# A change to a kernel

A Trainium2 kernel in raw Bass. Each change is traced through the code before it is run; then its result is given, and at the end why.

## The inputs

From the reference program:

~~~python
kernel_name = 'mk_cond_resid_d2_seqx_r4_0ec575'
~~~

The reference program's inputs, by name, type and shape:

~~~text
x: float32 [64, 64, 1024]
itok_B_8_3872: int32 [64]
itok_B_0_7: int32 [64]
L0_cond_log_dt: float32 [64]
L0_cond_C: float32 [64, 64, 2]
L0_cond_log_A_real: float32 [64, 64]
L0_cond_A_imag: float32 [64, 64]
L0_cond_D: float32 [64]
L1_cond_W: float32 [1024, 1024]
L1_cond_Wr: float32 [8, 1024]
L1_cond_A: float32 [8, 16, 1024]
L1_cond_B: float32 [8, 1024, 16]
~~~

## The kernel

This version passes the check below. Parts that the changes do not touch are left out, as marked.

~~~python
import math
from contextlib import ExitStack
import concourse.bass as bass
from concourse import mybir
F32 = mybir.dt.float32
F32R = mybir.dt.float32r
I32 = mybir.dt.int32
U32 = mybir.dt.uint32
ALU = mybir.AluOpType
ACT = mybir.ActivationFunctionType
P = 128
SEQS, HEADS, LEN = 64, 64, 1024
MODES = 64
CH = LEN // P
PAIRS = HEADS // 2
EXPERTS, RANK = 8, 16
ER = EXPERTS * RANK
LANG_BIAS, SCALING = 5.0, 2.0
WCOLS = LEN + ER + EXPERTS
BANKS = [(0, 384), (384, 768), (768, WCOLS)]
BANK_ORDER = (2, 0, 1)
GATE = BANKS[2]
H0 = LEN - GATE[0]
L0 = H0 + ER
SPAN = P
POWERS = SPAN + 1
CARRIED = CH - 1
EVENS, ODDS = slice(0, CARRIED, 2), slice(1, CARRIED - 1, 2)
KPITCH = 2 * P
DUO = 4
DUOS = HEADS // DUO
MAGIC = 1.5 * 2.0 ** 23
LN2_HI, LN2_LO = 0.693359375, -2.12194440054690583e-4
TWO_PI = 6.283185
def cond_resid_kernel(nc, x, lengths, languages, log_dt, C, log_A_real, A_imag, D, W, Wr, A, B, out):
    kpad = nc.dram_tensor("kpad", (PAIRS, KPITCH, 2), F32, kind="Internal").ap()
    kpad_rows = nc.dram_tensor("kpad_rows", (DUO, KPITCH), F32, kind="Internal").ap()
    with ExitStack() as ctx:
        def sb(name, shape, dt=F32):
            return ctx.enter_context(nc.sbuf_tensor(name, shape, dt))
        def pb(name, shape):
            return ctx.enter_context(nc.psum_tensor(name, shape, F32))
        def sem(name):
            return ctx.enter_context(nc.semaphore(name))
# ... lines 45 to 52 left out
        rows = [sb(f"rows{s}", [P, LEN]) for s in range(2)]
        xt = [sb(f"xt{s}", [P, CH, P]) for s in range(2)]
        u_hi = [sb(f"u_hi{s}", [P, CH, P], F32R) for s in range(2)]
# ... lines 56 to 87 left out
        Z = sb("Z", [P, DUO, POWERS])
# ... lines 89 to 99 left out
        DT_RE, TURNS, CC_RE, CC_IM, A_RE, AA_RE, A_IM, AA_IM = range(8)
# ... lines 101 to 150 left out
        def par_psum(k):
            return pg[:, k * HEADS:(k + 2) * HEADS]
        W_, A_, WR_, B_ = range(4)
        TILE = [(A_, in_pm, 0), (W_, in_pc, 6), (W_, in_pm, 7), (WR_, in_pm2, 0), (W_, in_pm, 0), (W_, in_pc, 1),
                (W_, in_pm, 2), (W_, in_pc, 3), (W_, in_px, 4), (B_, in_pc, 0), (W_, in_px, 5)]
        WTILES = len(TILE)
        def w_tile(n):
            return [k for k, t in enumerate(TILE) if t[0] == W_ and t[2] == n][0]
        def tile_views(k, wide, narrow):
            what, place, n = TILE[k]
            if what == B_:
                return place, narrow[:, :].rearrange("e (c o) -> e c o", c=CH)
            if what == WR_:
                return (place[:, 0:CH * EXPERTS].rearrange("p (c e) -> p c e", c=CH),
                        wide[:, :, LEN + ER:WCOLS])
            c0 = LEN if what == A_ else n * P
            return place, wide[:, :, c0:c0 + P]
        rows_in = [sem(f"rows_in{s}") for s in range(2)]
        toe_in = [sem(f"toe_in{s}") for s in range(2)]
        result_dma = [sem(f"result_dma{s}") for s in range(2)]
        px_full = sem("px_full")
        xt_ready, uhi_ready, ulo_ready = sem("xt_ready"), sem("uhi_ready"), sem("ulo_ready")
# ... lines 173 to 175 left out
        v_full, v_copied, scan, swap_ready = sem("v_full"), sem("v_copied"), sem("scan"), sem("swap_ready")
        shi_ready, slo_ready = sem("shi_ready"), sem("slo_ready")
        near_done, conv_done, merged = sem("near_done"), sem("conv_done"), sem("merged")
        yhi_ready, ylo_ready = sem("yhi_ready"), sem("ylo_ready")
# ... lines 180 to 189 left out
        far_step, far_waved, far_magged, chunk_ready = sem("far_step"), sem("far_waved"), sem("far_magged"), sem("chunk_ready")
        gen_staged, scan_staged = sem("gen_staged"), sem("scan_staged")
        turn_ready, mag_ready = sem("turn_ready"), sem("mag_ready")
        angle_step, angle_ready = sem("angle_step"), sem("angle_ready")
        sin_ready, z_ready = sem("sin_ready"), sem("z_ready")
        z_half, z2_half, row_full = sem("z_half"), sem("z2_half"), sem("row_full")
        z_swapped, z2_ready = sem("z_swapped"), sem("z2_ready")
        k_ready, k_stored = sem("k_ready"), sem("k_stored")
        pad_stored = sem("pad_stored")
        block = ctx.enter_context(nc.Block())
        LOOPS = PAIRS // 2 - 2
        START = 16
        ROUTER = 9
        SCAN = 8
        SWAPS = 3
        DT_STEPS = 16
        A_STEPS = 24
        CC_STEPS = 48
        @block.sync
        def _(sp):
            sp.dma_start(logs[:, MODES:MODES + 1], log_dt.rearrange("(h a) -> h a", a=1)).then_inc(logs_in, 16)
            sp.dma_start(logs[:, 0:MODES], log_A_real).then_inc(logs_in, 16)
            sp.dma_start(a_im, A_imag).then_inc(par_in, 16)
            sp.dma_start(c_in, C).then_inc(par_in, 16)
            def load_rows(b, m):
                i, s = 2 * b + m, m % 2
                for h in range(2):
                    sp.dma_start(rows[s][h * SEQS:(h + 1) * SEQS, :],
                                 bass.AP(x.tensor, (2 * i + h) * LEN, [[HEADS * LEN, SEQS], [1, LEN]])
                                 ).then_inc(rows_in[s], 16)
            def load_w(n):
                sp.dma_start(w_rows[n], W[n * P:(n + 1) * P, :]).then_inc(w_in[n], 16)
            def store_kernel(b, m):
                i, s = 2 * b + m, m % 2
                sp.wait_ge(k_ready, i + 1)
                sp.dma_start(bass.AP(kpad.tensor, i * (2 * KPITCH), [[2, P], [1, 2]]), k_col[s][:, :]
                             ).then_inc(k_stored, 16)
            def load_toe(b, m, first=False):
                i, s = 2 * b + m, m % 2
                if not first:
                    sp.wait_ge(tlo_ready, i - 1)
                sp.wait_ge(k_stored, 16 * i + 16)
                sp.dma_start(toe[s][:, :, :], bass.AP(kpad.tensor, i * (2 * KPITCH) + 2, [[2, P], [2, P], [1, 2]])
                             ).then_inc(toe_in[s], 16)
            def store_row(j):
                sp.wait_ge(k_ready, j + 1)
                sp.dma_start(bass.AP(kpad_rows.tensor, j * (2 * KPITCH), [[KPITCH, 2], [1, P]]), k_row[j][:, :]
                             ).then_inc(k_stored, 16)
            def load_toe_rows(j):
                sp.wait_ge(k_stored, 16 * j + 16)
                sp.dma_start(toe_rows[j], bass.AP(kpad_rows.tensor, j * (2 * KPITCH) + 1, [[1, P], [KPITCH, 2], [1, P]])
                             ).then_inc(toe_in[j], 16)
            load_rows(0, 0)
            sp.dma_start(a_rows, A.rearrange("e r d -> (e r) d")).then_inc(a_in, 16)
            load_w(6)
            sp.dma_start(len_i[:, :], bass.AP(lengths.tensor, 0, [[0, P], [1, SEQS]])).then_inc(small_in, 16)
            for h in range(2):
                sp.dma_start(lang_i[h * SEQS:(h + 1) * SEQS, :],
# ... lines 248 to 253 left out
            sp.dma_start(d_col[:, :], D.rearrange("(h a) -> h a", a=1)).then_inc(d_in, 16)
            sp.dma_start(wr_rows[:, :], bass.AP(Wr.tensor, 0, [[P, CH], [LEN, EXPERTS], [1, P]])).then_inc(wr_in, 16)
            load_w(0)
            for f in range(2):
                sp.dma_start(b_rows[:, :, f * 4:(f + 1) * 4, :].rearrange("p e o r -> p e (o r)"),
                             B[:, f * 512:(f + 1) * 512, :].rearrange("e (p o) r -> p e (o r)", o=4)
                             ).then_inc(b_in, 16)
            sp.wait_ge(px_full, 1)
            load_w(1)
            sp.wait_ge(wt_full, 1)
# ... lines 264 to 267 left out
            sp.wait_ge(tables, 3)
            sp.dma_start(bass.AP(kpad.tensor, 2 * P, [[2 * KPITCH, PAIRS], [1, 2]]), k_first[:, :]).then_inc(pad_stored, 16)
            with nc.allow_non_contiguous_dma(reason="four samples"):
                sp.dma_start(bass.AP(kpad_rows.tensor, P, [[KPITCH, DUO], [1, 1]]), k_first[0:DUO, :]
# ... lines 272 to 278 left out
            load_toe_rows(1)
            sp.wait_ge(px_full, 2)
            load_w(5)
            sp.wait_ge(wt_full, w_tile(0) + 1)
            load_w(4)
            sp.wait_ge(wt_full, w_tile(1) + 1)
            load_rows(0, 2)
            sp.wait_ge(wt_full, w_tile(5) + 1)
            load_rows(0, 3)
            store_kernel(0, 2)
            load_toe(0, 2)
            sp.wait_ge(px_full, 3)
            load_rows(0, 4)
            sp.wait_ge(pm_free, 6)
            for h in range(2):
                sp.dma_start(bass.AP(out.tensor, h * LEN, [[HEADS * LEN, SEQS], [1, LEN]]),
                             result[0][h * SEQS:(h + 1) * SEQS, :]).then_inc(result_dma[0], 16)
            store_kernel(0, 3)
            load_toe(0, 3)
            def step(b, m, rows_left=True):
                if rows_left:
                    sp.wait_ge(px_full, 2 * b + m + 3)
                    load_rows(b, m + 4)
                store_kernel(b, m + 3)
                load_toe(b, m + 3)
            step(0, 1)
            with sp.Fori(1, LOOPS) as b:
                for m in range(2):
                    step(b, m)
            step(LOOPS, 0, rows_left=False)
            def store_last(j, heads):
                n = BANK_ORDER[j]
                c0, c1 = BANKS[n][0], min(BANKS[n][1], LEN)
                sp.wait_ge(pm_free, 3 * PAIRS + j + 1)
                for h in heads:
                    sp.dma_start(bass.AP(out.tensor, (HEADS - 2 + h) * LEN + c0, [[HEADS * LEN, SEQS], [1, c1 - c0]]),
                                 result[1][h * SEQS:(h + 1) * SEQS, c0:c1]).then_inc(result_dma[1], 16)
            store_last(0, range(2))
            store_last(1, range(2))
            store_last(2, range(1))
        @block.gpsimd
        def _(pool):
# ... lines 321 to 342 left out
            for o in range(8):
                vec.tensor_copy(b_sorted[:, o, :, :], b_rows[:, :, o, :]).then_inc(b_ready, 1)
            pool.wait_ge(xt_ready, 2)
            pool.wait_ge(uhi_ready, 2)
            pool.wait_ge(ulo_ready, 1)
            vec.tensor_tensor(u_lo[1][:, :, :], xt[1][:, :, :], u_hi[1][:, :, :].bitcast(F32), ALU.subtract
# ... lines 349 to 360 left out
            def stage_gen(g):
                vec.tensor_copy(gen_tab[:, :, :], tab[:, DT_RE:CC_IM + 1, bass.ds(g * DUO, DUO)]
                                ).then_inc(gen_staged, 1)
            def stage_scan(g):
                vec.tensor_copy(scan_tab[:, :, :], tab[:, A_RE:AA_IM + 1, bass.ds(g * DUO, DUO)]
                                ).then_inc(scan_staged, 1)
            pool.wait_ge(scan, SCAN * 2)
            stage_scan(1)
            with pool.Fori(1, LOOPS) as b:
                pool.wait_ge(z2_ready, b + 2)
                stage_gen(b + 2)
                pool.wait_ge(scan, SCAN * (2 * b + 2))
                stage_scan(b + 1)
            pool.wait_ge(scan, SCAN * (2 * LOOPS + 2))
            stage_scan(LOOPS + 1)
        def scan_scalar(k, j, h, staged):
            if staged:
                n = 2 * (j % 2) + h
                return scan_tab[:, k - A_RE, n:n + 1]
            return tab[:, k, 2 * j + h:2 * j + h + 1]
        def gen_scalar(k, g, h, staged):
            if staged:
                return gen_tab[:, k, h:h + 1]
            return tab[:, k, DUO * g + h:DUO * g + h + 1]
        @block.scalar
        def _(act):
            def weight(k):
                act.wait_ge(wt_full, k + 1)
                turned, hi = tile_views(k, w_hi, bt_hi)
                nc.scalar.activation(hi, turned, ACT.Copy).then_inc(whi_ready, 1)
            def copy_parameters(k, n):
                act.wait_ge(prm_full, n)
                nc.scalar.activation(tab[:, k:k + 2, :], par_psum(k).rearrange("p (k h) -> p k h", k=2), ACT.Copy
                                     ).then_inc(prm_ready, 1)
            def turns_of(g, staged, heads=range(DUO)):
                for h in heads:
                    ins = nc.scalar.activation(turn[:, h, :], pos[:, :], ACT.Identity, bias=phase[:, 0:1],
                                               scale=gen_scalar(TURNS, g, h, staged))
                if heads[-1] == DUO - 1:
                    ins.then_inc(turn_ready, 1)
            def magnitudes(g, staged, reused=False):
                if reused:
                    act.wait_ge(z_ready, g)
                for h in range(DUO):
                    ins = nc.scalar.activation(mag[:, h, :], pos[:, :], ACT.Exp,
                                               scale=gen_scalar(DT_RE, g, h, staged))
                ins.then_inc(mag_ready, 1)
            def waves(g):
                act.wait_ge(angle_ready, g + 1)
                nc.scalar.activation(angle[:, :, :], angle[:, :, :], ACT.Sin, scale=-TWO_PI).then_inc(sin_ready, 1)
            def swap_powers(g, heads=slice(0, DUO)):
                act.wait_ge(z_ready, g + 1)
                for out_half, in_half in (halves, halves[::-1]):
                    ins = nc.scalar.activation(z_swap[out_half, heads, :], Z[in_half, heads, 0:SPAN], ACT.Copy)
                return ins
            def turn_powers(g, staged):
                act.wait_ge(ct_full, 2 * g)
                for h in range(DUO):
                    ins = nc.scalar.activation(Z2[:, h, :], Z[:, h, 0:SPAN], ACT.Copy, scale=gen_scalar(CC_RE, g, h, staged))
                ins.then_inc(z_swapped, 1)
            def turn_second_powers():
                for h in (2, 3):
                    ins = nc.scalar.activation(Z2[:, h, :], Z[:, h, 0:SPAN], ACT.Copy, scale=gen_scalar(CC_RE, 0, h, False))
                ins.then_inc(z_swapped, 1)
            def kernel_row(j):
                act.wait_ge(row_full, j + 1)
                nc.scalar.activation(k_row[j][:, :], row_psum[:, j, :], ACT.Copy).then_inc(k_ready, 1)
            def split_rows(b, m, first=False):
                i, s = 2 * b + m, m % 2
                act.wait_ge(px_full, i + 1)
                if not first:
                    act.wait_ge(ylo_ready, i - 1)
                nc.scalar.activation(xt[s][:, :, :], px[:, :, :], ACT.Copy).then_inc(xt_ready, 1)
                if not first:
                    act.wait_ge(conv_done, i - 1)
                nc.scalar.activation(u_hi[s][:, :, :], px[:, :, :], ACT.Copy).then_inc(uhi_ready, 1)
            def split_toe(b, m, back=toe_back, first=False):
                i, s = 2 * b + m, m % 2
                act.wait_ge(toe_in[s], 16 * (b + m // 2) + 16)
                if not first:
                    act.wait_ge(near_done, i)
                nc.scalar.activation(t_hi[:, :, :], back[s], ACT.Copy).then_inc(thi_ready, 1)
            def split_obs(b, m, first=False):
                i, s = 2 * b + m, m % 2
                act.wait_ge(z_ready, b + m // 2 + 1)
                if not first:
                    act.wait_ge(conv_done, i - 1)
                nc.scalar.activation(zo_hi[s][:, :, :], z_back[s], ACT.Copy, scale=sigma[:, 0:1]
                                     ).then_inc(zhi_ready, 1)
            def split_ctr(b, m):
                act.wait_ge(ct_full, 2 * b + m + 1)
                nc.scalar.activation(c_hi[:, :, :], ct_psum, ACT.Copy).then_inc(chi_ready, 1)
            def swap_state(i, chunks, source):
                for out_half, in_half in (halves, halves[::-1]):
                    ins = nc.scalar.activation(swapped[out_half, :, chunks, :], source[in_half, :, chunks, :], ACT.Copy)
                return ins
            def copy_states(b, m, first=False):
                i = 2 * b + m
                act.wait_ge(v_full, i + 1)
                if not first:
                    act.wait_ge(slo_ready, i)
                nc.scalar.activation(state[:, :, EVENS, :], v_psum[:, :, EVENS, :], ACT.Copy)
                swap_state(i, slice(0, CARRIED - 1, 2), v_psum).then_inc(v_copied, 1)
            def swap_odd(b, m, n):
                i = 2 * b + m
                act.wait_ge(scan, SCAN * i + 2 * n + 2)
                swap_state(i, slice(2 * n + 1, 2 * n + 2), state).then_inc(swap_ready, 1)
            def split_states(b, m, first=False):
                i = 2 * b + m
                act.wait_ge(scan, SCAN * (i + 1))
                if not first:
                    act.wait_ge(conv_done, i)
                nc.scalar.activation(s_hi[:, :, :, :], state[:, :, :, :], ACT.Copy).then_inc(shi_ready, 1)
            def split_y(b, m):
                s = m % 2
                act.wait_ge(merged, 2 * b + m + 1)
                nc.scalar.activation(y_hi[s][:, :, :], xt[s][:, :, :], ACT.Copy).then_inc(yhi_ready, 1)
            def ratios(b, m):
                act.wait_ge(router, ROUTER * (2 * b + m) + 2)
                nc.scalar.activation(ratio[:, :], top[:, 0:1], ACT.Exp, scale=-1.0, bias=top[:, 1:2]
                                     ).then_inc(ratio_ready, 1)
            def split_gated(b, m):
                act.wait_ge(gt_full, 2 * b + m + 1)
                nc.scalar.activation(gt_hi[:, :], pg[:, 0:P], ACT.Copy).then_inc(gthi_ready, 1)
            def evacuate(b, m, j):
                i, s = 2 * b + m, m % 2
                n = BANK_ORDER[j]
                c0, c1 = BANKS[n][0], min(BANKS[n][1], LEN)
                if j == 0:
                    act.wait_ge(result_dma[s], START + 32 * (b + (m - s) // 2))
                act.wait_ge(proj_done, 3 * i + (j + 1))
                nc.scalar.activation(result[s][:, c0:c1], pm[:, n, 0:c1 - c0], ACT.Copy).then_inc(pm_free, 1)
            def store(b, m, c0=0, c1=LEN, heads=range(2)):
                i, s = 2 * b + m, m % 2
                act.wait_ge(pm_free, 3 * i + 6)
                for h in heads:
                    act.dma_start(bass.AP(out.tensor, (2 * i + h) * LEN + c0, [[HEADS * LEN, SEQS], [1, c1 - c0]]),
                                  result[s][h * SEQS:(h + 1) * SEQS, c0:c1]).then_inc(result_dma[s], 16)
            act.sem_inc(pm_free, 3)
            for s in range(2):
# ... lines 501 to 516 left out
            swap_powers(0, slice(0, 2)).then_inc(z_half, 1)
            act.wait_ge(px_full, 1)
            nc.scalar.activation(u_hi[0][:, :, :], px[:, :, :], ACT.Copy).then_inc(uhi_ready, 1)
            split_ctr(0, 0)
            act.wait_ge(ulo_ready, 1)
            nc.scalar.activation(xt[0][:, :, :], px[:, :, :], ACT.Copy).then_inc(xt_ready, 1)
            kernel_row(0)
            weight(0)
# ... lines 525 to 588 left out
            evacuate(0, 1, 0)
            evacuate(0, 1, 1)
            copy_states(0, 3)
            split_y(0, 2)
            nc.scalar.activation(warm[:, :], phase[:, 0:1], ACT.Exp)
            for n in range(3):
                swap_odd(0, 3, n)
            split_states(0, 3)
            def step(b, m, rows_left=True, kernels=True):
                split_toe(b, m + 1)
                if rows_left:
                    split_ctr(b, m + 2)
                    split_obs(b, m + 2)
                evacuate(b, m - 1, 2)
                if rows_left:
                    split_rows(b, m + 2)
                ratios(b, m)
                if kernels and m == 0:
                    act.wait_ge(gen_staged, b)
                    turns_of(None, True)
                if kernels and m == 1:
                    swap_powers(b + 2)
                store(b, m - 1)
                split_gated(b, m)
                if kernels and m == 0:
                    magnitudes(None, True)
                    waves(b + 2)
                if kernels and m == 1:
                    turn_powers(b + 2, True)
                for j in range(2):
                    evacuate(b, m, j)
                split_y(b, m + 1)
                if rows_left:
                    copy_states(b, m + 2)
                    if kernels and m == 0:
                        nc.scalar.activation(warm[:, :], phase[:, 0:1], ACT.Exp)
                    for n in range(3):
                        swap_odd(b, m + 2, n)
                    split_states(b, m + 2)
# ... lines 628 to 643 left out
        def _(dve):
            n_par = [0]
            def par_step(ins, behind=0):
                n_par[0] += 1
                ins.then_inc(par_dve, 1)
                dve.wait_ge(par_dve, n_par[0] - behind)
# ... lines 650 to 661 left out
            vec.tensor_scalar(phase[:, 2:4], phase[:, 0:2], TWO_PI, None, ALU.mult).then_inc(tables, 1)
            def angles(g, more=1):
                dve.wait_ge(turn_ready, g + 1)
                vec.tensor_scalar(angle[:, :, :], turn[:, :, :], MAGIC, None, ALU.add).then_inc(angle_step, 1)
                dve.wait_ge(angle_step, g + 1 + more)
                vec.scalar_tensor_tensor(out=angle[:, :, :], in0=angle[:, :, :], scalar=MAGIC, in1=turn[:, :, :],
                                         op0=ALU.subtract, op1=ALU.subtract).then_inc(angle_ready, 1)
            def powers(g, first=False):
                dve.wait_ge(sin_ready, g + 1)
                dve.wait_ge(mag_ready, g + 1)
                if not first:
                    dve.wait_ge(zlo_ready, 2 * g)
                    dve.wait_ge(z_swapped, g)
                vec.tensor_tensor(Z[:, :, :], angle[:, :, :], mag[:, :, :], ALU.mult).then_inc(z_ready, 1)
# ... lines 676 to 743 left out
            def far_turns():
                for f in range(2):
                    vec.tensor_scalar(far_turn[:, f, :], tab[:, TURNS, :], float(SPAN << f), None, ALU.mult
                                      ).then_inc(far_step, 1)
            def far_phases():
                dve.wait_ge(far_step, 2)
                for q in range(2):
                    vec.tensor_scalar(far_wave[:, q, :, :], far_turn[:, :, :], phase[:, q:q + 1], MAGIC, ALU.add, ALU.add
                                      ).then_inc(far_step, 1)
                dve.wait_ge(far_step, 4)
                vec.scalar_tensor_tensor(
                    out=far_wave[:, :, :, :].rearrange("p q f h -> p q (f h)"),
                    in0=far_wave[:, :, :, :].rearrange("p q f h -> p q (f h)"), scalar=MAGIC,
                    in1=far_turn[:, :, :].rearrange("p f h -> p (f h)").unsqueeze(1).to_broadcast([P, 2, 2 * HEADS]),
                    op0=ALU.subtract, op1=ALU.subtract).then_inc(far_step, 1)
            def low_weight(k):
                dve.wait_ge(whi_ready, k + 1)
                turned, hi = tile_views(k, w_hi, bt_hi)
                vec.tensor_tensor(tile_views(k, w_lo, bt_lo)[1], turned, hi.bitcast(F32), ALU.subtract
                                  ).then_inc(wlo_ready, 1)
            def split_rows(b, m, source=None):
                i, s = 2 * b + m, m % 2
                if source is None:
                    dve.wait_ge(xt_ready, i + 1)
                    source = xt[s]
                dve.wait_ge(uhi_ready, i + 1)
                vec.tensor_tensor(u_lo[s][:, :, :], source[:, :, :], u_hi[s][:, :, :].bitcast(F32), ALU.subtract
                                  ).then_inc(ulo_ready, 1)
            def split_toe(b, m, back=toe_back):
                dve.wait_ge(thi_ready, 2 * b + m + 1)
                vec.tensor_tensor(t_lo[:, :, :], back[m % 2], t_hi[:, :, :].bitcast(F32), ALU.subtract
                                  ).then_inc(tlo_ready, 1)
            def split_obs(b, m):
                s = m % 2
                dve.wait_ge(zhi_ready, 2 * b + m + 1)
                vec.scalar_tensor_tensor(out=zo_lo[s][:, :, :], in0=z_back[s], scalar=sigma[:, 0:1],
                                         in1=zo_hi[s][:, :, :].bitcast(F32), op0=ALU.mult, op1=ALU.subtract
                                         ).then_inc(zlo_ready, 1)
            def split_ctr(b, m, kernel=True):
                i, s = 2 * b + m, m % 2
                dve.wait_ge(chi_ready, i + 1)
                if kernel:
                    vec.reduce_sum(k_col[s][:, :], ct_psum[:, :, 0:MODES], axis=mybir.AxisListType.X).then_inc(k_ready, 1)
                vec.tensor_tensor(c_lo[:, :, :], ct_psum, c_hi[:, :, :].bitcast(F32), ALU.subtract
                                  ).then_inc(clo_ready, 1)
            def rotate_powers(g, staged):
                dve.wait_ge(z_swapped, g + 1)
                for h in range(DUO):
                    ins = vec.scalar_tensor_tensor(out=Z2[:, h, :], in0=z_swap[:, h, :],
                                                   scalar=gen_scalar(CC_IM, g, h, staged), in1=Z2[:, h, :],
                                                   op0=ALU.mult, op1=ALU.add)
                ins.then_inc(z2_ready, 1)
            def turn_first_powers():
                dve.wait_ge(prm_ready, 2)
                dve.wait_ge(z_ready, 1)
                for h in range(2):
                    ins = vec.tensor_scalar(Z2[:, h, :], Z[:, h, 0:SPAN], gen_scalar(CC_RE, 0, h, False), None, ALU.mult)
                ins.then_inc(z_half, 1)
            def rotate_first_powers(j):
                if j:
                    dve.wait_ge(z_swapped, 1)
                else:
                    dve.wait_ge(z_half, 2)
                for h in (2 * j, 2 * j + 1):
                    ins = vec.scalar_tensor_tensor(out=Z2[:, h, :], in0=z_swap[:, h, :],
                                                   scalar=gen_scalar(CC_IM, 0, h, False), in1=Z2[:, h, :],
                                                   op0=ALU.mult, op1=ALU.add)
                ins.then_inc((z2_half, z2_ready)[j], 1)
            def scan_states(b, m, staged=True):
                i = 2 * b + m
                start = SCAN * i
                def add(chunks, source, at, name, into=None):
                    for h in range(2):
                        ins = vec.scalar_tensor_tensor(
                            out=state[:, h, chunks, :], in0=source[:, h, at, :],
                            scalar=scan_scalar(name, m if staged else i, h, staged),
                            in1=(state if into is None else into)[:, h, chunks, :], op0=ALU.mult, op1=ALU.add)
                    ins.then_inc(scan, 1)
                dve.wait_ge(v_copied, i + 1)
                add(ODDS, state, slice(0, CARRIED - 1, 2), A_RE, into=v_psum)
                dve.wait_ge(scan, start + 1)
                add(ODDS, swapped, slice(0, CARRIED - 1, 2), A_IM)
                yield
                for n in range(2):
                    one, two = slice(2 * n + 1, 2 * n + 2), slice(2 * n + 3, 2 * n + 4)
                    dve.wait_ge(scan, start + 2 * n + 2)
                    add(two, state, one, AA_RE)
                    dve.wait_ge(scan, start + 2 * n + 3)
                    dve.wait_ge(swap_ready, SWAPS * i + n + 1)
                    add(two, swapped, one, AA_IM)
                    yield
                dve.wait_ge(scan, start + 6)
                add(slice(2, CARRIED, 2), state, ODDS, A_RE)
                dve.wait_ge(scan, start + 7)
                dve.wait_ge(swap_ready, SWAPS * i + 3)
                add(slice(2, CARRIED, 2), swapped, ODDS, A_IM)
                yield
            def split_states(b, m):
                i = 2 * b + m
                dve.wait_ge(shi_ready, i + 1)
                vec.tensor_tensor(s_lo[:, :, :, :], state[:, :, :, :], s_hi[:, :, :, :].bitcast(F32), ALU.subtract
                                  ).then_inc(slo_ready, 1)
            def hold():
                vec.tensor_copy(held[:, :], lang_f[:, :])
            def merge(b, m):
                i, s = 2 * b + m, m % 2
                dve.wait_ge(ulo_ready, i + 1)
                dve.wait_ge(conv_done, i + 1)
                hold()
                for h in range(2):
                    ins = vec.copy_predicated(xt[s][:, :, h * SEQS:(h + 1) * SEQS], valid[:, :, :], pc[:, h, :, :])
                ins.then_inc(merged, 1)
            def split_y(b, m):
                i, s = 2 * b + m, m % 2
                dve.wait_ge(yhi_ready, i + 1)
                vec.tensor_tensor(y_lo[s][:, :, :], xt[s][:, :, :], y_hi[s][:, :, :].bitcast(F32), ALU.subtract
                                  ).then_inc(ylo_ready, 1)
            def route(b, m):
                i = 2 * b + m
                gate = pm[:, 2, :]
                base = ROUTER * i
                dve.wait_ge(gate_done, i + 1)
                vec.tensor_tensor(logits[:, :], gate[:, L0:L0 + EXPERTS], bias[:, :], ALU.add).then_inc(router, 1)
                dve.wait_ge(router, base + 1)
                hold()
                vec.max(top[:, :], logits[:, :]).then_inc(router, 1)
                dve.wait_ge(router, base + 2)
                hold()
                vec.max_index(top_at[:, :], top[:, :], logits[:, :]).then_inc(router, 1)
                dve.wait_ge(router, base + 3)
                vec.tensor_copy(top_no[:, :], top_at[:, 0:2]).then_inc(router, 1)
                dve.wait_ge(ratio_ready, i + 1)
                vec.tensor_scalar(half_sum[:, :], ratio[:, :], 1.0 / SCALING, 1.0 / SCALING, ALU.mult, ALU.add
                                  ).then_inc(router, 1)
                dve.wait_ge(router, base + 5)
                vec.reciprocal(weight[:, 0:1], half_sum[:, :]).then_inc(router, 1)
                dve.wait_ge(router, base + 6)
                vec.tensor_tensor(weight[:, 1:2], weight[:, 0:1], ratio[:, :], ALU.mult).then_inc(router, 1)
                vec.tensor_scalar(gate1[:, :], expert_no[:, :], top_no[:, 0:1], weight[:, 0:1],
                                  ALU.is_equal, ALU.mult)
                dve.wait_ge(router, base + 7)
                vec.tensor_scalar(gate2[:, :], expert_no[:, :], top_no[:, 1:2], weight[:, 1:2],
                                  ALU.is_equal, ALU.mult).then_inc(router, 1)
                dve.wait_ge(router, base + 8)
                vec.tensor_tensor(gates[:, :], gate1[:, :], gate2[:, :], ALU.add).then_inc(router, 1)
                dve.wait_ge(router, base + 9)
                vec.tensor_tensor(gated[:, :, :], gate[:, H0:L0].rearrange("p (e r) -> p e r", e=EXPERTS),
                                  gates[:, :].unsqueeze(2).to_broadcast([P, EXPERTS, RANK]), ALU.mult
                                  ).then_inc(gated_ready, 1)
            def split_gated(b, m):
                dve.wait_ge(gthi_ready, 2 * b + m + 1)
                vec.tensor_tensor(gt_lo[:, :], pg[:, 0:P], gt_hi[:, :].bitcast(F32), ALU.subtract
                                  ).then_inc(gtlo_ready, 1)
# ... lines 897 to 927 left out
            dve.wait_ge(masks, 4)
            dve.wait_ge(xt_ready, 1)
            merge(0, 0)
            split_y(0, 0)
# ... lines 932 to 964 left out
            split_states(0, 2)
            split_toe(0, 2)
            powers(2)
            split_gated(0, 1)
            split_rows(0, 3)
            merge(0, 2)
            rotate_powers(2, False)
            scanning = scan_states(0, 3)
            next(scanning)
            split_y(0, 2)
            for _ in scanning:
                pass
            split_states(0, 3)
            def step(b, m, rows_left=True, kernels=True):
                split_toe(b, m + 1)
                if rows_left:
                    split_ctr(b, m + 2)
                    split_obs(b, m + 2)
                if kernels and m == 1:
                    powers(b + 2)
                route(b, m)
                if rows_left:
                    split_rows(b, m + 2)
                if kernels and m == 0:
                    angles(b + 2)
                split_gated(b, m)
                merge(b, m + 1)
                if kernels and m == 1:
                    rotate_powers(b + 2, True)
                split_y(b, m + 1)
                if rows_left:
                    dve.wait_ge(scan_staged, b + m // 2 + 1)
                    for _ in scan_states(b, m + 2):
                        pass
                    split_states(b, m + 2)
            with dve.Fori(1, LOOPS) as b:
                for m in range(2):
                    step(b, m)
            step(LOOPS, 0, kernels=False)
            step(LOOPS, 1, kernels=False)
            step(LOOPS + 1, 0, rows_left=False, kernels=False)
            route(LOOPS + 1, 1)
            split_gated(LOOPS + 1, 1)
        @block.tensor
        def _(pe):
            pe.wait_ge(ident_ready, 1)
            def turn_weight(k):
                what, place, n = TILE[k]
                loaded, staged = {W_: (w_in[n], w_rows[n]), A_: (a_in, a_rows), WR_: (wr_in, wr_rows),
                                  B_: (b_ready, b_sorted)}[what]
                pe.wait_ge(loaded, 8 if what == B_ else 16)
                before = [j for j in range(k) if TILE[j][1] is place]
                if before:
# ... lines 1018 to 1039 left out
            def keep_busy(place, n):
                for _ in range(n):
                    nc.tensor.transpose(place, ident[:, :], ident[:, :])
            def kernel_row(j):
                if j:
                    pe.wait_ge(k_ready, j)
                for h in range(2):
                    ins = nc.tensor.matmul(row_psum[:, j, :], pick[:, h, :], Z2[:, 2 * j + h, :], start=h == 0,
                                           stop=h == 1, skip_group_check=True)
                ins.then_inc(row_full, 1)
            def turn_parameters(k):
                for n in range(2):
                    ins = nc.tensor.transpose(par_psum(k)[:, n * HEADS:(n + 1) * HEADS], par[:, k + n, :],
                                              ident[0:HEADS, 0:HEADS])
                ins.then_inc(prm_full, 1)
            def turn_rows(b, m, first=False):
                i, s = 2 * b + m, m % 2
                pe.wait_ge(rows_in[s], 32 * (b + m // 2 + 1))
                if not first:
                    pe.wait_ge(v_copied, i)
                    pe.wait_ge(scan, SCAN * (i - 1) + 1)
                for c in range(CH):
                    ins = nc.tensor.transpose(px[:, c, :], rows[s][:, c * P:(c + 1) * P], ident[:, :])
                ins.then_inc(px_full, 1)
            def three(out, left, right, first, last):
                (l_hi, l_lo), (r_hi, r_lo) = left, right
                for n, (l, r) in enumerate(((l_hi, r_hi), (l_hi, r_lo), (l_lo, r_hi))):
                    ins = nc.tensor.matmul(out, l, r, start=first and n == 0, stop=last and n == 2,
                                           skip_group_check=True)
                return ins
            def convolve(b, m, first=False):
                i, s = 2 * b + m, m % 2
                pe.wait_ge(uhi_ready, i + 1)
                pe.wait_ge(ulo_ready, i + 1)
                pe.wait_ge(thi_ready, i + 1)
                pe.wait_ge(tlo_ready, i + 1)
                if not first:
                    pe.wait_ge(merged, i)
                for h in range(2):
                    tok = slice(h * SEQS, (h + 1) * SEQS)
                    ins = three(pc[:, h, :, :], (t_hi[:, h, :], t_lo[:, h, :]),
                                (u_hi[s][:, :, tok], u_lo[s][:, :, tok]), True, False)
                ins.then_inc(near_done, 1)
                pe.wait_ge(zhi_ready, i + 1)
                pe.wait_ge(zlo_ready, i + 1)
                pe.wait_ge(shi_ready, i + 1)
                pe.wait_ge(slo_ready, i + 1)
                for h in range(2):
                    ins = three(pc[:, h, 1:CH, :], (zo_hi[s][:, h, :], zo_lo[s][:, h, :]),
                                (s_hi[:, h, :, :], s_lo[:, h, :, :]), False, True)
                ins.then_inc(conv_done, 1)
            def control(b, m):
                i, s = 2 * b + m, m % 2
                pe.wait_ge(uhi_ready, i + 1)
                pe.wait_ge(ulo_ready, i + 1)
                pe.wait_ge(chi_ready, i + 1)
                pe.wait_ge(clo_ready, i + 1)
                for h in range(2):
                    tok = slice(h * SEQS, (h + 1) * SEQS)
                    ins = three(v_psum[:, h, :, :], (c_hi[:, h, :], c_lo[:, h, :]),
                                (u_hi[s][:, 0:CARRIED, tok], u_lo[s][:, 0:CARRIED, tok]), True, True)
                ins.then_inc(v_full, 1)
            def turn_powers(b, m, first=False):
                if not first:
                    pe.wait_ge(z2_ready, b + m // 2 + 1)
                for h in range(2):
                    ins = nc.tensor.transpose(ct_psum[:, h, :], Z2[:, 2 * (m % 2) + h, :], ident[:, :])
                ins.then_inc(ct_full, 1)
            def add_lora(n):
                c0, c1 = BANKS[n][0], min(BANKS[n][1], LEN)
                for g, w in ((gt_hi, bt_hi), (gt_lo, bt_hi), (gt_hi, bt_lo)):
                    ins = nc.tensor.matmul(pm[:, n, 0:c1 - c0], g[:, :], w[:, c0:c1], start=False,
                                           stop=w is bt_lo, skip_group_check=True)
                ins.then_inc(proj_done, 1)
            def project(b, m, j, c0=0, c1=CH):
                i, s = 2 * b + m, m % 2
                n = BANK_ORDER[j]
                o0, o1 = BANKS[n]
                if c0 == 0:
                    pe.wait_ge(pm_free, 3 * i + (j + 1))
                for c in range(c0, c1):
                    for y, w in ((y_hi, w_hi), (y_lo, w_hi), (y_hi, w_lo)):
                        ins = nc.tensor.matmul(pm[:, n, 0:o1 - o0], y[s][:, c, :], w[:, c, o0:o1],
                                               start=(c == 0 and y is y_hi and w is w_hi),
                                               stop=(c == CH - 1 and w is w_lo), skip_group_check=True)
                if j == 0 and c1 == CH:
                    ins.then_inc(gate_done, 1)
            def turn_gates(b, m, tables_split):
                pe.wait_ge(gated_ready, 2 * b + m + 1)
                pe.wait_ge(clo_ready, tables_split)
                nc.tensor.transpose(pg[:, 0:P], gated[:, :, :].rearrange("p e r -> p (e r)"), ident[:, :]
                                    ).then_inc(gt_full, 1)
            def add_loras(b, m):
                pe.wait_ge(gthi_ready, 2 * b + m + 1)
                pe.wait_ge(gtlo_ready, 2 * b + m + 1)
                add_lora(BANK_ORDER[0])
                add_lora(BANK_ORDER[1])
            def wait_y(b, m):
                pe.wait_ge(yhi_ready, 2 * b + m + 1)
                pe.wait_ge(ylo_ready, 2 * b + m + 1)
            pe.wait_ge(par_dve, A_STEPS)
            turn_parameters(0)
# ... lines 1142 to 1152 left out
            kernel_row(0)
            pe.wait_ge(xt_ready, 1)
            control(0, 0)
            turn_weight(2)
# ... lines 1157 to 1174 left out
            project(0, 0, 0, 6, 8)
            pe.wait_ge(v_copied, 2)
            pe.wait_ge(scan, SCAN + 1)
            turn_weight(8)
            pe.wait_ge(wlo_ready, w_tile(2) + 1)
# ... lines 1180 to 1197 left out
            turn_powers(0, 3)
            wait_y(0, 1)
            project(0, 1, 0)
            turn_rows(0, 3)
            project(0, 1, 1)
            project(0, 1, 2, 0, 4)
            turn_gates(0, 1, 4)
            convolve(0, 2)
            add_loras(0, 1)
            control(0, 3)
            project(0, 1, 2, 4, 8)
            add_lora(BANK_ORDER[2])
            turn_rows(0, 4)
            def step(b, m, rows_left=True, ahead=True):
                if rows_left:
                    turn_powers(b, m + 2)
                wait_y(b, m)
                project(b, m, 0)
                project(b, m, 1)
                turn_gates(b, m, 2 * b + m + 3 if rows_left else PAIRS)
                convolve(b, m + 1)
                add_loras(b, m)
                if rows_left:
                    control(b, m + 2)
                project(b, m, 2, 0, 7)
                if ahead:
                    turn_rows(b, m + 3)
                project(b, m, 2, 7, 8)
                add_lora(BANK_ORDER[2])
            with pe.Fori(1, LOOPS) as b:
                for m in range(2):
                    step(b, m)
            step(LOOPS, 0)
            step(LOOPS, 1, ahead=False)
            step(LOOPS + 1, 0, rows_left=False, ahead=False)
            wait_y(LOOPS + 1, 1)
            project(LOOPS + 1, 1, 0)
            project(LOOPS + 1, 1, 1)
            turn_gates(LOOPS + 1, 1, PAIRS)
            project(LOOPS + 1, 1, 2, 0, 3)
            add_loras(LOOPS + 1, 1)
            project(LOOPS + 1, 1, 2, 3, 8)
            add_lora(BANK_ORDER[2])
_INS = ["x", "itok_B_8_3872", "itok_B_0_7", "L0_cond_log_dt", "L0_cond_C", "L0_cond_log_A_real", "L0_cond_A_imag",
        "L0_cond_D", "L1_cond_W", "L1_cond_Wr", "L1_cond_A", "L1_cond_B"]
def kernel(**inputs):
    import numpy as _np
# ... lines 1245 to 1249 left out
    for name in _INS:
        a = _np.ascontiguousarray(inputs[name])
        arrays[f"in_{name}"] = a
        args.append(nc.dram_tensor(f"in_{name}", a.shape, _mybir.dt.from_np(a.dtype), kind="ExternalInput").ap())
    args.append(nc.dram_tensor("out_0", (SEQS, HEADS, LEN), _mybir.dt.float32, kind="ExternalOutput").ap())
# ... lines 1255 to 1258 left out
~~~

## The check

Each version is built for the chip and then run in the instruction-level simulator with its race detector on. The run must end, and the outputs must be finite and agree with the reference within bounds. A version can fail by a data race, a semaphore race, a deadlock, NaN or inf, wrong values, a read of memory that it has not written, or a refusal by the build. The simulator fills memory that was never written with NaN and refuses most reads of bytes that still belong to an earlier tile.

## Change 1, to the kernel above

~~~diff
--- before.py
+++ after.py
@@ -29,6 +29,7 @@
 KPITCH = 2 * P
 DUO = 4
 DUOS = HEADS // DUO
+SQUARE, HALF = 32, LEN // 2
 MAGIC = 1.5 * 2.0 ** 23
 LN2_HI, LN2_LO = 0.693359375, -2.12194440054690583e-4
 TWO_PI = 6.283185
@@ -199,6 +200,8 @@
         block = ctx.enter_context(nc.Block())
         LOOPS = PAIRS // 2 - 2
         START = 16
+        TURNED_BY_PE = 64
+        BLOCK_LOADS = 16 * 8
         ROUTER = 9
         SCAN = 8
         SWAPS = 3
@@ -217,6 +220,16 @@
                     sp.dma_start(rows[s][h * SEQS:(h + 1) * SEQS, :],
                                  bass.AP(x.tensor, (2 * i + h) * LEN, [[HEADS * LEN, SEQS], [1, LEN]])
                                  ).then_inc(rows_in[s], 16)
+            def load_blocks(b, m):
+                i, s = 2 * b + m, m % 2
+                for k in range(P // SQUARE):
+                    for d in range(SEQS // SQUARE):
+                        sp.dma_start(
+                            rows[s][k * SQUARE:(k + 1) * SQUARE, d * HALF:(d + 1) * HALF].rearrange(
+                                "p (n l) -> p n l", l=SQUARE),
+                            bass.AP(x.tensor, 2 * i * LEN + k * SQUARE + d * (SQUARE * HEADS * LEN),
+                                    [[HEADS * LEN, SQUARE], [P, 2 * CH], [1, SQUARE]])
+                        ).then_inc(rows_in[s], 16)
             def load_w(n):
                 sp.dma_start(w_rows[n], W[n * P:(n + 1) * P, :]).then_inc(w_in[n], 16)
             def store_kernel(b, m):
@@ -288,7 +301,7 @@
             store_kernel(0, 2)
             load_toe(0, 2)
             sp.wait_ge(px_full, 3)
-            load_rows(0, 4)
+            load_blocks(0, 4)
             sp.wait_ge(pm_free, 6)
             for h in range(2):
                 sp.dma_start(bass.AP(out.tensor, h * LEN, [[HEADS * LEN, SEQS], [1, LEN]]),
@@ -297,11 +310,13 @@
             load_toe(0, 3)
             def step(b, m, rows_left=True):
                 if rows_left:
-                    sp.wait_ge(px_full, 2 * b + m + 3)
-                    load_rows(b, m + 4)
+                    sp.wait_ge(xt_ready, 2 * b + m + 3)
+                    load_blocks(b, m + 4)
                 store_kernel(b, m + 3)
                 load_toe(b, m + 3)
-            step(0, 1)
+            sp.wait_ge(px_full, 4)
+            load_blocks(0, 5)
+            step(0, 1, rows_left=False)
             with sp.Fori(1, LOOPS) as b:
                 for m in range(2):
                     step(b, m)
@@ -434,6 +449,11 @@
                 if not first:
                     act.wait_ge(conv_done, i - 1)
                 nc.scalar.activation(u_hi[s][:, :, :], px[:, :, :], ACT.Copy).then_inc(uhi_ready, 1)
+            def split_turned(b, m):
+                i, s = 2 * b + m, m % 2
+                act.wait_ge(xt_ready, i + 1)
+                act.wait_ge(conv_done, i - 1)
+                nc.scalar.activation(u_hi[s][:, :, :], xt[s][:, :, :], ACT.Copy).then_inc(uhi_ready, 1)
             def split_toe(b, m, back=toe_back, first=False):
                 i, s = 2 * b + m, m % 2
                 act.wait_ge(toe_in[s], 16 * (b + m // 2) + 16)
@@ -598,10 +618,10 @@
                 split_toe(b, m + 1)
                 if rows_left:
                     split_ctr(b, m + 2)
-                    split_obs(b, m + 2)
                 evacuate(b, m - 1, 2)
                 if rows_left:
-                    split_rows(b, m + 2)
+                    split_turned(b, m + 2)
+                    split_obs(b, m + 2)
                 ratios(b, m)
                 if kernels and m == 0:
                     act.wait_ge(gen_staged, b)
@@ -769,6 +789,15 @@
                 dve.wait_ge(uhi_ready, i + 1)
                 vec.tensor_tensor(u_lo[s][:, :, :], source[:, :, :], u_hi[s][:, :, :].bitcast(F32), ALU.subtract
                                   ).then_inc(ulo_ready, 1)
+            def turn_rows(b, m):
+                i, s = 2 * b + m, m % 2
+                dve.wait_ge(rows_in[s], TURNED_BY_PE + BLOCK_LOADS * (b + m // 2 - 1))
+                dve.wait_ge(ylo_ready, i - 1)
+                for d in range(SEQS // SQUARE):
+                    turned = xt[s][:, :, :].rearrange("p c (h d b) -> p h c d b", h=2, b=SQUARE)[:, :, :, d, :]
+                    blocks = rows[s][:, d * HALF:(d + 1) * HALF].rearrange("p (h c l) -> p h c l", h=2, l=SQUARE)
+                    ins = vec.transpose(turned, blocks)
+                ins.then_inc(xt_ready, 1)
             def split_toe(b, m, back=toe_back):
                 dve.wait_ge(thi_ready, 2 * b + m + 1)
                 vec.tensor_tensor(t_lo[:, :, :], back[m % 2], t_hi[:, :, :].bitcast(F32), ALU.subtract
@@ -974,20 +1003,22 @@
             split_y(0, 2)
             for _ in scanning:
                 pass
-            split_states(0, 3)
-            def step(b, m, rows_left=True, kernels=True):
+            turn_rows(0, 4)
+            def step(b, m, rows_left=True, kernels=True, ahead=True):
                 split_toe(b, m + 1)
                 if rows_left:
                     split_ctr(b, m + 2)
+                route(b, m)
+                split_states(b, m + 1)
+                if rows_left:
+                    split_rows(b, m + 2)
+                split_gated(b, m)
+                if rows_left:
                     split_obs(b, m + 2)
+                if kernels and m == 0:
+                    angles(b + 2)
                 if kernels and m == 1:
                     powers(b + 2)
-                route(b, m)
-                if rows_left:
-                    split_rows(b, m + 2)
-                if kernels and m == 0:
-                    angles(b + 2)
-                split_gated(b, m)
                 merge(b, m + 1)
                 if kernels and m == 1:
                     rotate_powers(b + 2, True)
@@ -996,13 +1027,14 @@
                     dve.wait_ge(scan_staged, b + m // 2 + 1)
                     for _ in scan_states(b, m + 2):
                         pass
-                    split_states(b, m + 2)
+                if ahead:
+                    turn_rows(b, m + 3)
             with dve.Fori(1, LOOPS) as b:
                 for m in range(2):
                     step(b, m)
             step(LOOPS, 0, kernels=False)
-            step(LOOPS, 1, kernels=False)
-            step(LOOPS + 1, 0, rows_left=False, kernels=False)
+            step(LOOPS, 1, kernels=False, ahead=False)
+            step(LOOPS + 1, 0, rows_left=False, kernels=False, ahead=False)
             route(LOOPS + 1, 1)
             split_gated(LOOPS + 1, 1)
         @block.tensor
@@ -1088,8 +1120,11 @@
                     ins = three(pc[:, h, 1:CH, :], (zo_hi[s][:, h, :], zo_lo[s][:, h, :]),
                                 (s_hi[:, h, :, :], s_lo[:, h, :, :]), False, True)
                 ins.then_inc(conv_done, 1)
-            def control(b, m):
-                i, s = 2 * b + m, m % 2
+            def control(b, m, alone=False):
+                i, s = 2 * b + m, m % 2
+                if alone:
+                    pe.wait_ge(v_copied, i)
+                    pe.wait_ge(scan, SCAN * (i - 1) + 1)
                 pe.wait_ge(uhi_ready, i + 1)
                 pe.wait_ge(ulo_ready, i + 1)
                 pe.wait_ge(chi_ready, i + 1)
@@ -1207,8 +1242,7 @@
             control(0, 3)
             project(0, 1, 2, 4, 8)
             add_lora(BANK_ORDER[2])
-            turn_rows(0, 4)
-            def step(b, m, rows_left=True, ahead=True):
+            def step(b, m, rows_left=True):
                 if rows_left:
                     turn_powers(b, m + 2)
                 wait_y(b, m)
@@ -1218,18 +1252,15 @@
                 convolve(b, m + 1)
                 add_loras(b, m)
                 if rows_left:
-                    control(b, m + 2)
-                project(b, m, 2, 0, 7)
-                if ahead:
-                    turn_rows(b, m + 3)
-                project(b, m, 2, 7, 8)
+                    control(b, m + 2, alone=True)
+                project(b, m, 2)
                 add_lora(BANK_ORDER[2])
             with pe.Fori(1, LOOPS) as b:
                 for m in range(2):
                     step(b, m)
             step(LOOPS, 0)
-            step(LOOPS, 1, ahead=False)
-            step(LOOPS + 1, 0, rows_left=False, ahead=False)
+            step(LOOPS, 1)
+            step(LOOPS + 1, 0, rows_left=False)
             wait_y(LOOPS + 1, 1)
             project(LOOPS + 1, 1, 0)
             project(LOOPS + 1, 1, 1)
~~~

### Trace

1. Diff, in order.
 - Constants: `SQUARE = 32`, `HALF = 512`, `TURNED_BY_PE = 64`, `BLOCK_LOADS = 128`.
 - SP: new `load_blocks` fills `rows[s]` with 32-sequence blocks on `rows_in[s]`. It serves i = 4 and later. The step waits on `xt_ready` instead of `px_full`, and i = 5 gets its own `px_full` wait.
 - ACT: `split_turned` reads `xt[s]` and writes `u_hi[s]`. `split_obs` moves behind it.
 - DVE: `turn_rows` transposes `rows` into `xt` and increments `xt_ready`. The step order changes: `split_states` is delayed one step, and `split_obs`, `angles` and `powers` go behind `split_gated`.
 - PE: `turn_rows` leaves the steady step, and `control(..., alone=True)` takes over its two waits. The last bank of `BANK_ORDER` is projected in one call.

2. Semaphore totals for `rows_in`. Rows 0 to 3 use two DMAs of 16 each, so each slot reaches 64. A block load makes 4 * 2 = 8 DMAs, which is 128. `TURNED_BY_PE + BLOCK_LOADS * (b + m // 2 - 1)` for (0,4) gives 192, and for (1,3), i = 5, gives 64 + 128 = 192 on slot 1. For (1,4), i = 6, it gives 320. All are full totals, so no partial completion can meet the wait.

3. Layout. The source offset is `2*i*LEN + k*32 + d*(32*HEADS*LEN)`, with partition stepping by sequence, n by 128 samples over 2 * 8 chunks, and l by sample. Since 8 * 128 = 1024 = `LEN`, n = 8h + c. After 32x32 transposes, partition 32k + l holds sample c*128 + 32k + l of sequence 32d + b, placed at column h*64 + d*32 + b. That matches the token slices `h * SEQS`. Both operands are F32 in SBUF on 128 partitions with three free dims (2, 8, 32). The Trainium skill's VectorE page describes exactly such independent 32x32 blocks. The layout closes.

4. Does a block load overwrite rows still being read? Load i + 4 goes into the slot of i + 2. `sp.wait_ge(xt_ready, 2 * b + m + 3)` is met after the transpose of i + 2. For i = 5, `px_full` 4 covers PE's read of rows 3. For i = 4, `px_full` 3 covers rows 2. Closed.

5. Does `turn_rows` overwrite `xt[s]` early? It waits `ylo_ready, i - 1`, that is `split_y` of i - 2, which follows `yhi_ready` and `merged`. All earlier users of that slot are done. `xt_ready` passes from ACT to DVE: DVE had met `xt_ready` 4 in `split_rows(0, 3)` before incrementing to 5. Ordered.

6. `u_hi[s]` for i' = i + 2: `act.wait_ge(conv_done, i' - 1)` puts it after convolve i, and PE's control for i lies earlier in PE order. `u_lo` follows through `uhi_ready`. No overlap.

7. Delayed `split_states`. At (1,0), DVE runs `split_states(1, 1)`, i = 3, needing `shi_ready` 4, which ACT's prologue `split_states(0, 3)` supplies. ACT's `copy_states(1, 2)` waits `slo_ready` 4, met by that call. PE's `convolve(1, 1)` waits `slo_ready` 4 after `turn_gates`, whose `gated_ready` comes from the earlier `route`. Progress holds.

8. `control(..., alone=True)` for i' = 4 waits `v_copied` 4 and `scan` 8*3 + 1 = 25. The prologue's i = 3 copy and scan supply both, so `v_psum` is free and the removed PE waits are replaced.

9. Step (1,0), circular waits? DVE: `route(1, 0)` needs `ratio_ready` 3. ACT reaches `ratios` after `split_turned(1, 2)` (`xt_ready` 5 from the prologue turn, `conv_done` 3) and `split_obs(1, 2)` (`z_ready` 3, from the three prologue powers). ACT then needs `gen_staged` 1, given by the pool at b = 1 after `z2_ready` 3, runs `turns_of`, `store(1, -1)` and `split_gated(1, 0)`. DVE's `split_gated` proceeds, then `angles(3)`; ACT's `magnitudes` and `waves(3)` follow. No cycle in this trip.

10. Step (1,1) has a different generator stage. ACT's unchanged lines run `ratios(b, m)`, then
 `if kernels and m == 1: swap_powers(b + 2)`, then `store(b, m - 1)`, then `split_gated(b, m)`.
 `swap_powers(3)` opens with `act.wait_ge(z_ready, g + 1)`, so `z_ready` must be 4.

11. Who increments `z_ready` to 4? `powers(g)` ends in `.then_inc(z_ready, 1)`. The numbering (`turn_first_powers` waits 1, `split_obs` waits b + m // 2 + 1) gives g + 1 after `powers(g)`. The prologue ends at `powers(2)`, value 3. The fourth is `powers(3)`, in DVE's step (1,1).

12. Where does it stand now? The new DVE order is `route`, `split_states`, `split_rows`, `split_gated(b, m)`, `split_obs`, then `powers(b + 2)`. `split_gated(1, 1)` begins with `dve.wait_ge(gthi_ready, 2 * b + m + 1)`, value 4. Only ACT's `split_gated(1, 1)` makes the fourth increment, and it stands behind `swap_powers(3)` in ACT's stream.

13. Could any other engine break this? `gthi_ready` is incremented by ACT's `split_gated` alone in the printed code, once per pair. `z_ready` comes from DVE's `powers`. The cycle is ACT at `z_ready >= 4`, held by DVE at `gthi_ready >= 4`, held by ACT. In-order engine streams cannot step over either wait. In the old order, `powers(b + 2)` preceded `route` and `split_gated`, so ACT was released first. PE joins the stall in `add_loras(1, 1)` at `gthi_ready` 4.

14. Left-out lines are prologue and setup. An extra `z_ready` increment there would contradict the waits in `magnitudes` and `split_obs`, so the count of 3 stands on the printed lines.

15. Weighing: layout, counts and buffer reuse close. The cross wait in the first loop trip at m = 1 depends only on program order and is met on every schedule. The forecast is a hang at b = 1, m = 1, with ACT in `swap_powers(3)` and DVE in `split_gated(1, 1)`.

Verdict before the run: it deadlocks (chance of passing: 3 in 100).

### Result

The version deadlocked.

~~~text
DeadlockException: Deadlock detected!
simulate(): machine quiescent with 9 timeline(s) still parked — deadlock:
  Core 0: ACT waits for DVE, DVE waits for ACT.
  The program has branches, so an instruction said to be still to come may never run.
  Core 0: ACT is stuck at I-763 (Activation, kernel.py:429): z_ready (Sem175) is 3 and must be >= 4. DVE I-1589 (TensorTensor, kernel.py:695) would add 1, but comes 5 instructions after I-1578, where DVE is stuck.
  Core 0: DVE is stuck at I-1578 (TensorTensor, kernel.py:924): gthi_ready (Sem133) is 3 and must be >= 4. ACT I-677 (Activation, kernel.py:504) adds 1 on each pass of its loop, and ACT is stuck in that loop at I-763; 5 more instructions would add to it.
  Core 0: PE is stuck at I-2623 (EventSemaphore, just before kernel.py:1146): gthi_ready (Sem133) is 3 and must be >= 4. ACT I-677 (Activation, kernel.py:504) adds 1 on each pass of its loop, and ACT is stuck in that loop at I-763; 5 more instructions would add to it.
  Core 0: PL is stuck at I-3175 (FusedRegOps, just before kernel.py:377): z2_ready (Sem180) is 3 and must be >= 4. DVE I-1599 (TensorScalarPtr, kernel.py:821) would add 1, but comes 13 instructions after I-1578, where DVE is stuck.
  Core 0: SP is stuck at I-3171 (FusedRegOps, just before kernel.py:238): 
~~~

## Trying a fix

Steps 10 to 13 found it: ACT I-763 is `swap_powers` at z_ready 3 of 4, DVE I-1578 is `split_gated` at gthi_ready 3 of 4. A repair must put ACT's `split_gated` before that wait; moving `swap_powers` keeps the new DVE order.

~~~diff
--- before.py
+++ after.py
@@ -627,6 +627,4 @@
                     act.wait_ge(gen_staged, b)
                     turns_of(None, True)
-                if kernels and m == 1:
-                    swap_powers(b + 2)
                 store(b, m - 1)
                 split_gated(b, m)
@@ -635,4 +633,5 @@
                     waves(b + 2)
                 if kernels and m == 1:
+                    swap_powers(b + 2)
                     turn_powers(b + 2, True)
                 for j in range(2):
~~~

ACT now makes the gthi_ready increment before it waits for `z_ready`. DVE can pass `split_gated`, `split_obs` and `powers`, which releases `swap_powers`; `rotate_powers` still waits for `z_swapped` from the later `turn_powers`. `z_swap` stays guarded through `gen_staged`. The remaining risk is a fault in later trips or in the left-out ACT epilogue that the hang hid, such as a race on `xt` or wrong values; the printed counts close. Chance of passing: 86 in 100.

The patched version passed the check.

The run confirms that the cycle is gone, and the check found no other fault behind it; the patched version was not run on a chip. The patch cures the fault and keeps DVE's new order. It gives up the place of `swap_powers` ahead of `store` and `split_gated` in ACT's stream. The sentence above that a repair must put ACT's `split_gated` before the wait for `z_ready` is too strict: moving `split_obs` and `powers` before `split_gated` on DVE would break the same cycle from the other side.

## Why change 1 failed

The deciding rule comes from the code, and the message confirms it: two in-order streams each wait for an increment issued later in the other. Before the change, DVE issued `powers(b + 2)` ahead of `route` and `split_gated`, so ACT's `swap_powers` had its count first. The Trainium skill's tensor-engine page calls ACT and DVE strict FIFO, so a chip would hang too.

The trace in hindsight. The forecast was right. Step 12 decided it, with steps 10 and 11. The recounts hold: `rows_in` 64, 192 and 320; `scan` 25; `v_copied` 4. Step 14 is wrong to call the left-out lines only prologue and setup: lines 628 to 643, between ACT's `step` and the DVE block, hold ACT's loop and its epilogue, so the forecast also rested on a loop that is not printed. The message settles both points: `z_ready` is 3, and ACT is stuck in its loop. It also confirms PE at `gthi_ready` 4 from step 13. The patched version keeps the block loads, the DVE transpose and the delayed `split_states`, so under the simulator the closed suspicions of steps 2 to 8 stay closed; it does not settle the chip.

To carry over. When a producer call is moved behind another call on the same engine, list the waits it now stands behind and check, for each branch such as m = 0 and m = 1 separately, whether the engine that satisfies them first waits for that producer, directly or through another engine.
